# A change to a kernel

A Trainium2 kernel in raw Bass. Each change is traced through the code before it is run; then its result is given, and at the end why.

## The inputs

The reference program's inputs, by name, type and shape:

~~~text
x: float32 [32, 56, 128]
ctx_768: float32 [32, 1500, 96]
L0_attn_Wq: float32 [16, 8, 128]
L0_attn_Wk: float32 [4, 8, 128]
L0_attn_Wv: float32 [4, 8, 128]
L0_attn_Wp: float32 [128, 128]
L0_attn_bp: float32 [128]
L0_xattn_Wq: float32 [128, 512]
L0_xattn_Wk: float32 [96, 512]
L0_xattn_Wv: float32 [96, 512]
L0_xattn_Wo: float32 [512, 128]
L0_xattn_bo: float32 [128]
L0_ffn_gate_w: float32 [128, 8]
L0_ffn_w_gate: float32 [8, 128, 256]
L0_ffn_w_up: float32 [8, 128, 256]
L0_ffn_w_down: float32 [8, 256, 128]
L0_ffn_ws_gate: float32 [128, 256]
L0_ffn_ws_up: float32 [128, 256]
L0_ffn_ws_down: float32 [256, 128]
~~~

## The kernel

This version passes the check below. Parts that the changes do not touch are left out, as marked.

~~~python
from contextlib import ExitStack
import numpy as np
import concourse.bass as bass
from concourse import mybir
ALU = mybir.AluOpType
ACT = mybir.ActivationFunctionType
F32 = mybir.dt.float32
F32R = mybir.dt.float32r
BF16 = mybir.dt.bfloat16
U32 = mybir.dt.uint32
AX = mybir.AxisListType
B, T, C = 32, 56, 128
PT = 2 * T
PAIRS = B // 2
KV, CX = 1500, 96
KT, NT = 125, 12
CHUNK = 4 * KT
XH, XD = 8, 64
XR = XH * T
SH, SG, SJ, SD = 16, 4, 4, 8
EX, ED = 8, 256
FB = 448
NB = B * T // FB
PPB = FB // PT
EPS = 1e-5
S_SCALE = SD ** -0.5
X_SCALE = XD ** -0.5
MASKED = -1e30
MAX_ROW = 24
SIDE = [(0, "S8", "main"), (1, "S3", "second"), (2, "S3", "second"), (3, "S4", "second"),
        (5, "Y0", "post"), (6, "S5", "second"), (7, "Y1", "post"), (8, "S6", "second"),
        (9, "mrow", "main"), (10, "S7", "second"), (11, "Y2", "post"), (12, "S8", "second"),
        (13, "S0q", "first"), (14, "S0k", "first"), (15, "S1", "first"), (16, "S1", "first"),
        (17, "S1", "first"), (18, "S1", "first"), (19, "X2T", "post"), (20, "S2", "first"),
        (21, "mrow", "second"), (22, "S3", "first"), (23, "S3", "first")]
S0K_STEP = 14
S1_GROUP = {15: 0, 16: 1, 17: 2, 18: 3}
S3_GROUP = {22: 0, 23: 1, 1: 2, 2: 3}
Y_HEADS = {5: (0, 1, 2), 7: (3, 4, 5), 11: (6, 7)}
MAXIMA = {1: (0, 1), 2: (2, 3), 3: (4,), 4: (5, 6), 5: (7,), 6: (8, 9), 7: (10,), 8: (11,),
          13: (0, 1), 14: (2,), 15: (3, 4), 16: (5,), 17: (6, 7), 18: (8,), 19: (9, 10), 20: (11,)}
LOOP_FROM, LOOP_TO = 2, PAIRS - 2
def parts(i):
    if not isinstance(i, int):
        return {"main", "post", "second", "first"}
    return {name for name, lo, hi in (("main", 0, PAIRS), ("post", 1, PAIRS + 1),
                                      ("second", -1, PAIRS - 1), ("first", -2, PAIRS - 2))
            if lo <= i < hi}
def side_count(i, step):
    here = sum(1 for s, _, part in SIDE if s < step and part in parts(i))
    if not isinstance(i, int):
        return len(SIDE) * i + (side_count(LOOP_FROM, 0) - len(SIDE) * LOOP_FROM + here)
    return here + sum(1 for j in range(-2, i) for _, _, part in SIDE if part in parts(j))
def side_count_before(i, step):
    if isinstance(i, int):
        return side_count(i - 1, step)
    return side_count(i, 0) - sum(1 for s, _, _ in SIDE if s >= step)
SIDE_END = side_count(PAIRS + 1, 0)
SPLIT_STEPS = [(-2, 16), (-2, 23), (-1, 3)]
EXPERTS = (EX,) + tuple(range(EX))
UNITS = 2 * len(EXPERTS)
GATE_STEPS = 21
CONST_COLS = 128 + 3 + 2 * PT + EX
def bass_decoder_layer(nc, x_t, x_n, ctx_n, ctx_t, s_wq_t, s_wkv_t, s_wp_t, s_bias, x_wq_t, x_wk_t, x_wv_t,
                       x_wo, gate_w, w_gate, w_up, w_down, consts, out):
    with ExitStack() as ctx:
        def sb(name, shape, dt=F32):
            return ctx.enter_context(nc.sbuf_tensor(name, shape, dt))
        def ps(name, shape):
            return ctx.enter_context(nc.psum_tensor(name, shape, F32))
        def sem(name):
            return ctx.enter_context(nc.semaphore(name))
# ... lines 73 to 94 left out
        x_rows = x_all[0:PT, 0:PAIRS * C]
# ... lines 96 to 109 left out
        o_t = sb("o_t", [C, PT])
        r1 = sb("r1", [PT, C])
        st1 = sb("st1", [PT, 6])
        mv1 = sb("mv1", [PT, 2])
        rstd1 = sb("rstd1", [PT, 2])
        x1 = sb("x1", [PT, C])
        x1t = sb("x1t", [C, PT])
        ct_raw = sb("ct_raw", [128, 3, CHUNK])
        ct_hi = sb("ct_hi", [CX + 1, 2, 3 * CHUNK], F32R)
        ct_lo = sb("ct_lo", [CX, 2, 3 * CHUNK], F32R)
        v_raw = sb("v_raw", [128, NT * CX])
        v_raw_t = v_raw[0:KT, :].rearrange("p (t c) -> p t c", t=NT)
        v_hi = sb("v_hi", [KT, 2, NT, CX + 1], F32R)
        v_lo = sb("v_lo", [KT, 2, NT, CX], F32R)
        xq_hi = sb("xq_hi", [CX + 1, 2, XR], F32R)
        xq_lo = sb("xq_lo", [CX, 2, XR], F32R)
        mx = sb("mx", [PT, 4, 3])
        negm = sb("negm", [PT, 4])
        p_hi = [sb(f"p_hi{n}", [128, 2, XR], F32R) for n in range(3)]
        p_lo = [sb(f"p_lo{n}", [128, 2, XR], F32R) for n in range(3)]
        u_s = sb("u_s", [128, XH, PT])
        ry = sb("ry", [PT, 4])
        acc = sb("acc", [PT, C])
        st2 = sb("st2", [PT, 6])
        mv2 = sb("mv2", [PT, 2])
        rstd2 = sb("rstd2", [PT, 2])
        x2 = sb("x2", [PT, C])
        ct_flat = ct_raw[:, :, :].rearrange("p c n -> p (c n)")
        u_flat = u_s[:, :, :].rearrange("p h n -> p (h n)")
        p_flat = p_s[0:PT, :, :].rearrange("p g n -> p (g n)")
        silu_s = ct_flat[:, 0:2 * FB].rearrange("p (k n) -> p k n", k=2)
        lg_t = silu_s[0:EX, :, :]
        hid = v_raw[:, 0:2 * FB].rearrange("p (k n) -> p k n", k=2)
        wgt_b = u_flat[:, 0:2 * FB].rearrange("p (k n) -> p k n", k=2)
        y_t = m_pl[:, :, :].rearrange("p j n -> p (j n)")[:, 0:FB]
        wt_hl = ct_hi[0:2 * EX, :, :].rearrange("p c n -> p (c n)")[:, 0:B * T]
        sel = ct_lo[0:2 * EX, :, :].rearrange("p c n -> p (c n)")[:, 0:EX * 128].rearrange("p (e m) -> p e m", e=EX)
        gt = p_flat[:, 0:8 * PAIRS * EX].rearrange("p (k q e) -> p k q e", k=8, e=EX)
# ... lines 148 to 155 left out
        rstd3 = sb("rstd3", [PT, 2, PPB])
        wq_f = p_s[0:XD, :, :].rearrange("p g n -> p (g n)")[:, 0:XH * C].rearrange("p (h c) -> p h c", h=XH)
        wk_f = p_s[0:XD, :, :].rearrange("p g n -> p (g n)")[:, XH * C:XH * (C + CX)].rearrange("p (h c) -> p h c", h=XH)
        wv_f = u_flat[0:XD, 0:XH * CX].rearrange("p (h c) -> p h c", h=XH)
        wo_f = v_raw[0:XD, 0:XH * C].rearrange("p (h c) -> p h c", h=XH)
        ps_a = [ps(f"ps_a{n}", [128, 512]) for n in range(2)]
        ps_b = [ps(f"ps_b{n}", [128, 2, 512]) for n in range(2)]
        ps_u = ps("ps_u", [128, 512])
        side = ps("side", [128, 512])
        cst_ld, sw_ld, xw_ld, swp_ld, bias_ld, gw_ld, w_ld, xt_ld, xn_ld, v_ld, out_st = (sem(n) for n in (
            "cst_ld", "sw_ld", "xw_ld", "swp_ld", "bias_ld", "gw_ld", "w_ld", "xt_ld", "xn_ld", "v_ld", "out_st"))
        ct_ld = [sem(f"ct_ld{c}") for c in range(3)]
        zeroed, pads_set, masks_set, prod_full, qk_set, vo_set, w_hi_set, w_split = (sem(n) for n in (
            "zeroed", "pads_set", "masks_set", "prod_full", "qk_set", "vo_set", "w_hi_set", "w_split"))
        side_full, side_free = sem("side_full"), sem("side_free")
        rows_set = sem("rows_set")
        a_full, a_max, b_full, pv_done = (sem(n) for n in ("a_full", "a_max", "b_full", "pv_done"))
        exp_hi, exp_raw, plo_set = (sem(n) for n in ("exp_hi", "exp_raw", "plo_set"))
        negm_set, xq_hi_set, u_set = (sem(n) for n in ("negm_set", "xq_hi_set", "u_set"))
        cthi_set, ctlo_set, vhi_set, vlo_set = (sem(n) for n in ("cthi_set", "ctlo_set", "vhi_set", "vlo_set"))
        q_hi_set, k_hi_set, rl_set, st1_set, mv1_set, ve1_set, rstd1_set, x1_set, xr_set, xb_set = (sem(n) for n in (
            "q_hi_set", "k_hi_set", "rl_set", "st1_set", "mv1_set", "ve1_set", "rstd1_set", "x1_set", "xr_set", "xb_set"))
        ry_set, acc_set, st2_set, mv2_set, ve2_set, rstd2_set, x2_set, x2_kept, x2t_hi_set = (
            sem(n) for n in ("ry_set", "acc_set", "st2_set", "mv2_set", "ve2_set", "rstd2_set", "x2_set",
                             "x2_kept", "x2t_hi_set"))
        gw_hi_set, gw_lo_set, sel_set, lg_full, lg_set, gate_step, gate_exp, wt_full, wt_set = (sem(n) for n in (
            "gw_hi_set", "gw_lo_set", "sel_set", "lg_full", "lg_set", "gate_step", "gate_exp", "wt_full", "wt_set"))
        g_full, up_full, wb_full, wb_set, silu_set, weighted, hid_set, hid_hi_set, hid_lo_set, down_done = (
            sem(n) for n in ("g_full", "up_full", "wb_full", "wb_set", "silu_set", "weighted", "hid_set", "hid_hi_set",
                             "hid_lo_set", "down_done"))
        y_set, fin_full, fin_set, st3_set, mv3_set, ve3_set, rstd3_set, out_set = (sem(n) for n in (
            "y_set", "fin_full", "fin_set", "st3_set", "mv3_set", "ve3_set", "rstd3_set", "out_set"))
        def bits(ap):
            return ap.bitcast(F32)
        def over(ap, shape):
            return ap.broadcast_to(shape)
        def iterate(eng, body, first, loop_from, loop_to, last):
            for i in range(first, loop_from):
                body(i)
            with eng.Fori(loop_from, loop_to) as i:
                body(i)
            for i in range(loop_to, last):
                body(i)
        def exists(n, count=B, first=0):
            return not isinstance(n, int) or first <= n < count
        def wait(eng, s, n):
            if not isinstance(n, int) or n > 0:
                eng.wait_ge(s, n)
        def take_wait(eng):
            if eng is nc.vector:
                nc.vector.memset(spare[:, 0:1], 0.0)
            else:
                taken[0] = taken[0] % 31 + 1
                nc.gpsimd.tensor_tensor(spare[:, taken[0]:taken[0] + 1], eps[:, 0:1], eps[:, 0:1], ALU.add)
        block = ctx.enter_context(nc.Block())
        @block.sync
        def _(sp):
# ... lines 213 to 217 left out
            for dst, src in ((wq_f, x_wq_t), (wk_f, x_wk_t), (wv_f, x_wv_t), (wo_f, x_wo)):
                sp.dma_start(dst, src.rearrange("(h d) c -> d h c", h=XH)).then_inc(xw_ld, 16)
            for c in range(3):
                sp.dma_start(ct_raw[0:CX, c, :], ctx_t[0:CX, c * CHUNK:(c + 1) * CHUNK]).then_inc(ct_ld[c], 16)
# ... lines 222 to 227 left out
            def body(i):
                if isinstance(i, int) and i == -2:
                    sp.wait_ge(side_free, side_count(-2, S0K_STEP) + 1)
                    sp.dma_start(xt[:, :], x_t[:, PT:2 * PT]).then_inc(xt_ld, 16)
                    for n, src in ((1, w_up), (2, w_down)):
                        sp.wait_ge(w_split, n)
                        sp.dma_start(x_all[:, :], src).then_inc(w_ld, 16)
                    return
                for s in range(2):
                    n = 2 * i + s
                    if exists(n + 2, first=1):
                        wait(sp, ctlo_set, 3 * (n + 1) + 3)
                        sp.dma_start(ct_raw[0:CX, 2, :], ctx_t[bass.ds((n + 2) * CX, CX), 2 * CHUNK:3 * CHUNK])\
                          .then_inc(ct_ld[2], 16)
                    if s == 0 and exists(i + 2, PAIRS):
                        wait(sp, xr_set, i + 2)
                        sp.dma_start(xn[:, :], x_n[bass.ds((i + 2) * PT, PT), :]).then_inc(xn_ld, 16)
                    for c in range(2):
                        if exists(n + 3, first=1):
                            wait(sp, ctlo_set, 3 * (n + 2) + c + 1)
                            sp.dma_start(ct_raw[0:CX, c, :],
                                         ctx_t[bass.ds((n + 3) * CX, CX), c * CHUNK:(c + 1) * CHUNK])\
                              .then_inc(ct_ld[c], 16)
                        if c == 0 and exists(n + 2, first=1):
                            wait(sp, vlo_set, n + 2)
                            sp.dma_start(v_raw_t, ctx_n[bass.ds((n + 2) * KT, KT), :]
                                         .rearrange("p (t c) -> p t c", t=NT)).then_inc(v_ld, 16)
                    if s == 1 and exists(i + 3, PAIRS):
                        sp.wait_ge(side_free, side_count(i, S0K_STEP) + 1)
                        sp.dma_start(xt[:, :], x_t[:, bass.ds((i + 3) * PT, PT)]).then_inc(xt_ld, 16)
            iterate(sp, body, -2, LOOP_FROM, PAIRS - 3, PAIRS)
            def store(c):
                sp.wait_ge(out_set, PPB * (c + 1))
                sp.dma_start(out[bass.ds(c * FB, FB), :].rearrange("(q p) n -> p q n", p=PT),
                             out_s[:, :, :]).then_inc(out_st, 16)
# ... lines 263 to 265 left out
        def _(pe):
# ... lines 267 to 276 left out
            def maxima(n, s, k):
                chunk, rows = k // 4, k % 4
                if k == 0:
                    pe.wait_ge(xq_hi_set, n + 1)
                if rows == 0:
                    pe.wait_ge(cthi_set, 3 * n + chunk + 1)
                wait(pe, a_max, 12 * n + k - 1)
                mm(ps_a[k % 2][0:PT, 0:CHUNK], xq_hi[0:CX, s, rows * PT:(rows + 1) * PT],
                   ct_hi[0:CX, s, chunk * CHUNK:(chunk + 1) * CHUNK], start=True, stop=True).then_inc(a_full, 1)
            def scores(i, s, t):
                n, u = 2 * i + s, t // 2
                if t == 0:
                    pe.wait_ge(side_free, (side_count(i, 9) if s else side_count_before(i, 21)) + 1)
                if t == 0 and isinstance(i, int) and i == 0 and s == 0:
                    pe.wait_ge(qk_set, 1)
# ... lines 292 to 294 left out
                if t % 2 == 0:
                    wait(pe, plo_set, 6 * n + u - 1)
                dst = ps_b[u % 2][0:KT, t % 2, 0:XR]
                keys = slice(t * KT, (t + 1) * KT)
# ... lines 299 to 303 left out
            def sums(n, s, u, k):
# ... lines 305 to 307 left out
                if t == 0:
                    pe.wait_ge(vlo_set, n + 1)
                    wait(pe, u_set, n)
                mm(ps_u[0:CX + 1, 0:XR], v_hi[:, s, t, :], p_hi[u % 3][0:KT, k, :],
                   start=(t == 0), stop=False, skip_group_check=True)
# ... lines 313 to 318 left out
            def side_work(i, step, name):
                wait(pe, side_free, side_count(i, step))
                if name == "S0q":
                    pe.wait_ge(xt_ld, 16 * (i + 3))
# ... lines 323 to 382 left out
                elif name == "X2T":
                    pe.wait_ge(x2_set, i)
                    ins = nc.tensor.transpose(side[:, 0:PT], x2[:, :], ident[0:PT, 0:PT])
                ins.then_inc(side_full, 1)
# ... lines 387 to 403 left out
            iterate(pe, body, -2, LOOP_FROM, LOOP_TO, PAIRS + 1)
            pe.wait_ge(side_free, SIDE_END)
            pe.wait_ge(gw_lo_set, 1)
            for c in range(NB):
                wait(pe, lg_set, c - 1)
                if c == 0:
                    pe.wait_ge(a_max, 12 * B)
# ... lines 411 to 421 left out
            def weights_t():
                pe.wait_ge(gate_step, GATE_STEPS)
                for c in range(NB):
                    wait(pe, wt_set, c)
                    for q in range(PPB):
                        ins = nc.tensor.transpose(w_bank[0:2 * EX, q * PT:(q + 1) * PT], w_hl[:, c * PPB + q, :],
                                                  ident[0:PT, 0:PT])
                    ins.then_inc(wt_full, 1)
                pe.wait_ge(wt_set, NB)
            def expert(c, q):
# ... lines 432 to 434 left out
                if main:
# ... lines 436 to 439 left out
                    if e < EX and half == 0:
                        wait(pe, wb_set, EX * c + e)
                    for dst, w, used, full in ((ps_a[q % 2], wsp[0], silu_set, g_full),
                                               (ps_b[0][:, q % 2, :], wsp[1], hid_set, up_full)):
                        wait(pe, used, n - 1)
                        dst = dst[:, 0:FB]
                        mm(dst, w[0][:, cols], moving[0], start=True, stop=False)
# ... lines 447 to 451 left out
                if late:
# ... lines 453 to 456 left out
                    if r == 0:
                        wait(pe, y_set, c)
                    h_hi, h_lo = p_hi[r % 3][:, 0, :], p_lo[r % 3][:, 0, :]
                    dst = ps_u[:, 0:FB]
# ... lines 461 to 464 left out
                if q == 4 and exists(c, NB + 1, 1):
                    pe.wait_ge(y_set, c)
                    wait(pe, fin_set, c - 1)
                    for k in range(PPB):
                        ins = nc.tensor.transpose(fin_bank[:, k * C:(k + 1) * C], y_t[:, k * PT:(k + 1) * PT], ident)
                    ins.then_inc(fin_full, 1)
            def experts(c):
                for q in range(UNITS if exists(c, NB) else 8):
                    expert(c, q)
            iterate(pe, experts, 0, 2, NB, NB + 1)
        @block.scalar
        def _(act):
            act_f = nc.scalar.activation
            def copy(dst, src):
                return act_f(dst, src, ACT.Copy)
            act.wait_ge(prod_full, 1)
# ... lines 481 to 483 left out
            def split_weights(n):
                act.wait_ge(w_ld, 16 * (n + 1))
                copy(wsp[n][0][:, :], x_all[:, :]).then_inc(w_hi_set, 1)
            def exp_first(n, u):
                act.wait_ge(b_full, 6 * n + u + 1)
                wait(act, pv_done, 6 * n + u - 2)
                act_f(p_hi[u % 3][0:KT, :, :], ps_b[u % 2][0:KT, :, 0:XR], ACT.Exp, scale=X_SCALE).then_inc(exp_hi, 1)
            def exp_second(n, u):
                act.wait_ge(exp_hi, 6 * n + u + 1)
                b = ps_b[u % 2][0:KT, :, 0:XR]
                act_f(b, b, ACT.Exp, scale=X_SCALE).then_inc(exp_raw, 1)
            def side_work(i, step, name):
                if name in ("S4", "S6", "S1", "S2") or name[0] == "Y":
                    return
                act.wait_ge(side_full, side_count(i, step) + 1)
                if name == "S0q":
                    copy(q_hi[:, :], side[:, 0:SJ * PT]).then_inc(q_hi_set, 1)
                elif name == "S0k":
                    act_f(k_hi[:, :], side[:, 0:PT], ACT.Identity, bias=k_ones).then_inc(k_hi_set, 1)
                elif name == "S3":
                    act_f(p_s[0:PT, S3_GROUP[step], :], side[0:PT, 0:SJ * PT], ACT.Exp, scale=S_SCALE)\
                        .then_inc(side_free, 1)
                elif name == "S5":
                    copy(o_t[:, :], side[:, 0:PT]).then_inc(side_free, 1)
                elif name == "S7":
                    copy(x1t[:, :], side[:, 0:PT]).then_inc(side_free, 1)
                elif name == "S8":
                    copy(xq_hi[0:CX, 1 - step // 12, :], side[0:CX, 0:XR]).then_inc(xq_hi_set, 1)
                elif name == "mrow":
                    copy(xq_hi[CX:CX + 1, 1 - step // 12, :], side[CX:CX + 1, 0:XR]).then_inc(side_free, 1)
                elif name == "X2T":
                    copy(x2t[0][:, bass.ds((i - 1) * PT, PT)], side[:, 0:PT]).then_inc(x2t_hi_set, 1)
            def split_ct(n, s, c):
                act.wait_ge(ct_ld[c], 16 * (n + 1))
                wait(act, b_full, 6 * (n - 2) + 2 * c + 2)
                copy(ct_hi[0:CX, s, c * CHUNK:(c + 1) * CHUNK], ct_raw[0:CX, c, :]).then_inc(cthi_set, 1)
            def split_v(n, s, part):
                tiles = slice(part * 4, part * 4 + 4)
                if part == 0:
                    act.wait_ge(v_ld, 16 * (n + 1))
                    wait(act, pv_done, 6 * (n - 1))
                copy(v_hi[:, s, tiles, 0:CX], v_raw_t[:, tiles, :]).then_inc(vhi_set, 1)
            def save_sums(n, s):
                act.wait_ge(pv_done, 6 * (n + 1))
                copy(u_s[0:CX + 1, :, s * T:(s + 1) * T],
                     ps_u[0:CX + 1, 0:XR].rearrange("p (h t) -> p h t", h=XH)).then_inc(u_set, 1)
            def body(i):
                here = parts(i)
# ... lines 532 to 564 left out
            def expert(c, q):
                e, half = EXPERTS[q // 2], q % 2
                n = UNITS * c + q
                if exists(c, NB):
# ... lines 569 to 572 left out
                    act.wait_ge(g_full, n + 1)
                    wait(act, hid_set, n - 1)
                    act_f(silu_s[:, q % 2, :], ps_a[q % 2][:, 0:FB], ACT.Silu).then_inc(silu_set, 1)
                    if e < EX and half == 0:
                        act.wait_ge(wb_full, EX * c + e + 1)
                        wait(act, weighted, 2 * (EX * c + e - 1))
                        copy(wgt_b[:, e % 2, :], ps_b[1][:, 0, 0:FB]).then_inc(wb_set, 1)
                if exists(c, NB) if q else exists(c, NB + 1, 1):
                    r = (q - 1) % UNITS
                    act.wait_ge(hid_set, n)
                    wait(act, down_done, n - 3)
                    copy(p_hi[r % 3][:, 0, :], hid[:, r % 2, :]).then_inc(hid_hi_set, 1)
                if q == 3 and exists(c, NB + 1, 1):
                    act.wait_ge(down_done, UNITS * c)
                    wait(act, fin_full, c - 1)
                    copy(y_t, ps_u[:, 0:FB]).then_inc(y_set, 1)
            def experts(c):
                for q in range(UNITS if exists(c, NB) else 8):
                    expert(c, q)
            iterate(act, experts, 0, 2, NB, NB + 1)
        @block.vector
        def _(dve):
# ... lines 595 to 613 left out
            dve.wait_ge(gw_hi_set, 1)
            tt(gw_hl[1][:, :], gw[:, :], bits(gw_hl[0][:, :]), ALU.subtract).then_inc(gw_lo_set, 1)
            def split_weights(n):
                dve.wait_ge(w_hi_set, n + 1)
                tt(wsp[n][1][:, :], x_all[:, :], bits(wsp[n][0][:, :]), ALU.subtract).then_inc(w_split, 1)
            def maxima(n, k):
                dve.wait_ge(a_full, 12 * n + k + 1)
                nc.vector.tensor_reduce(mx[:, k % 4, k // 4:k // 4 + 1], ps_a[k % 2][0:PT, 0:CHUNK], AX.X,
                                        ALU.max).then_inc(a_max, 1)
                if k == 11:
                    dve.wait_ge(a_max, 12 * (n + 1))
                    nc.vector.tensor_reduce(negm[:, :], mx[:, :, :], AX.X, ALU.max, negate=True).then_inc(negm_set, 1)
            def probs_lo(n, u):
                dve.wait_ge(exp_raw, 6 * n + u + 1)
                tt(p_lo[u % 3][0:KT, :, :], ps_b[u % 2][0:KT, :, 0:XR], bits(p_hi[u % 3][0:KT, :, :]),
                   ALU.subtract).then_inc(plo_set, 1)
            def side_work(i, step, name):
                use = side_count(i, step)
                if name in ("S3", "S5", "S7", "mrow"):
                    return
                if name not in ("S0q", "S0k", "S8", "X2T"):
                    dve.wait_ge(side_full, use + 1)
                if name == "S0q":
                    dve.wait_ge(q_hi_set, i + 3)
                    stt(q_s[:, :], bits(q_hi[:, :]), q_part, side[:, 0:SJ * PT], ALU.mult, ALU.add)\
                        .then_inc(side_free, 1)
                elif name == "S0k":
                    dve.wait_ge(k_hi_set, i + 3)
                    stt(k_s[:, :], bits(k_hi[:, :]), k_part, side[:, 0:PT], ALU.mult, ALU.add)
                    cp(v_s[:, :, 0:SD], side[0:PT, 128:128 + SG * SD].rearrange("p (g d) -> p g d", g=SG))\
                        .then_inc(side_free, 1)
                elif name == "S1":
                    at = 32 * S1_GROUP[step] + MAX_ROW
                    nc.vector.tensor_reduce(m_pl[0:PT, :, at:at + 1],
                                            side[0:PT, 0:SJ * PT].rearrange("p (j n) -> p j n", j=SJ), AX.X, ALU.max,
                                            negate=True).then_inc(side_free, 1)
                elif name == "S2":
                    tt(q_m[:, :], side[:, 0:SJ * PT], bits(q_s[:, :]), ALU.add).then_inc(side_free, 1)
                elif name == "S4":
                    o = side[0:PT, 0:SH * (SD + 1)].rearrange("p (h d) -> p h d", h=SH)
                    nc.vector.reciprocal(rl_s[:, :], side[0:PT, SD:SH * (SD + 1):SD + 1]).then_inc(rl_set, 1)
                    dve.wait_ge(rl_set, i + 2)
                    tt(o_s[:, :].rearrange("p (h d) -> p h d", h=SH), o[:, :, 0:SD],
                       over(rl_s[:, :, None], [PT, SH, SD]), ALU.mult).then_inc(side_free, 1)
                elif name == "S6":
                    dve.wait_ge(xr_set, i + 2)
                    tt(r1[:, :], side[0:PT, 0:C], xr[:, :], ALU.add).then_inc(side_free, 1)
                    dve.wait_ge(side_free, use + 1)
                    nc.vector.bn_stats(st1[:, :], r1[:, :]).then_inc(st1_set, 1)
                    dve.wait_ge(st1_set, i + 2)
                    take_wait(nc.vector)
                    nc.vector.bn_aggr(mv1[:, :], st1[:, :]).then_inc(mv1_set, 1)
                elif name == "S8":
                    buffer = 1 - step // 12
                    dve.wait_ge(xq_hi_set, 2 * i + step // 12 + 2)
                    tt(xq_lo[:, buffer, :], side[0:CX, 0:XR], bits(xq_hi[0:CX, buffer, :]), ALU.subtract)\
                        .then_inc(side_free, 1)
                elif name[0] == "Y":
                    heads = Y_HEADS[step]
                    if step == 5:
                        dve.wait_ge(xb_set, i)
                        wait(dve, x2_set, i - 1)
                    nc.vector.reciprocal(ry[:, 0:len(heads)], side[0:PT, C:len(heads) * (C + 1):C + 1])\
                        .then_inc(ry_set, 1)
                    dve.wait_ge(ry_set, 3 * (i - 1) + list(Y_HEADS).index(step) + 1)
                    for k, h in enumerate(heads):
                        ins = stt(acc[:, :], side[0:PT, k * (C + 1):k * (C + 1) + C], ry[:, k:k + 1],
                                  x_rows[:, bass.ds((i - 1) * C, C)] if h == 0 else acc[:, :], ALU.mult, ALU.add)
                        if k < len(heads) - 1:
                            ins.then_inc(acc_set, 1)
                            dve.wait_ge(acc_set, 5 * (i - 1) + {5: 0, 7: 2, 11: 4}[step] + k + 1)
                    ins.then_inc(side_free, 1)
                    dve.wait_ge(side_free, use + 1)
                elif name == "X2T":
                    dve.wait_ge(x2t_hi_set, i)
                    cols = bass.ds((i - 1) * PT, PT)
                    tt(x2t[1][:, cols], side[:, 0:PT], bits(x2t[0][:, cols]), ALU.subtract).then_inc(side_free, 1)
            def body(i):
                here = parts(i)
                for step in range(24):
                    s, t = step // 12, step % 12
                    if isinstance(i, int) and (i, step) in SPLIT_STEPS:
                        split_weights(SPLIT_STEPS.index((i, step)))
                    if t % 2 == 0:
                        if step == 0 and "post" in here:
                            probs_lo(2 * i - 1, 5)
                        elif step and "main" in here:
                            probs_lo(2 * i + (step - 1) // 12, (t // 2 - 1) % 6)
                    for at, name, part in SIDE:
                        if at == step and part in here:
                            side_work(i, step, name)
                    if step == 9 and "second" in here:
                        dve.wait_ge(rstd1_set, i + 2)
                        wait(dve, xb_set, i + 1)
                        ts(x1[:, :], r1[:, :], mv1[:, 0:1], rstd1[:, 1:2], ALU.subtract, ALU.mult).then_inc(x1_set, 1)
                    if step == 12 and "post" in here:
                        nc.vector.bn_stats(st2[:, :], acc[:, :]).then_inc(st2_set, 1)
                        dve.wait_ge(st2_set, i)
                        take_wait(nc.vector)
                        nc.vector.bn_aggr(mv2[:, :], st2[:, :]).then_inc(mv2_set, 1)
                    if step == 14 and "post" in here:
                        dve.wait_ge(rstd2_set, i)
                        wait(dve, x2_kept, i - 1)
                        ts(x2[:, :], acc[:, :], mv2[:, 0:1], rstd2[:, 1:2], ALU.subtract, ALU.mult).then_inc(x2_set, 1)
                    if ("second" if s else "main") in here:
                        for k in MAXIMA.get(step, ()):
                            maxima(2 * i + s + 1, k)
            iterate(dve, body, -2, LOOP_FROM, LOOP_TO, PAIRS + 1)
            steps = [0]
            def step(ins):
                steps[0] += 1
                ins.then_inc(gate_step, 1)
                dve.wait_ge(gate_step, steps[0])
            tt(sel, over(ident[0:2 * EX, 0:EX, None], [2 * EX, EX, 128]),
               over(ident[0:2 * EX, EX:2 * EX, None], [2 * EX, EX, 128]), ALU.add).then_inc(sel_set, 1)
            dve.wait_ge(side_full, SIDE_END + 1)
            logits = side[0:PT, 0:PAIRS * EX].rearrange("p (q e) -> p q e", q=PAIRS)
            full = [PT, PAIRS, EX]
            step(nc.vector.tensor_reduce(g1[:, 0, :], logits, AX.X, ALU.max, negate=True))
            step(tt(gt[:, 0, :, :], logits, over(g1[:, 0, :, None], full), ALU.add))
            dve.wait_ge(gate_exp, 1)
            step(nc.vector.tensor_reduce(g1[:, 1, :], gt[:, 1, :, :], AX.X, ALU.add))
            step(nc.vector.reciprocal(g1[:, 2, :], g1[:, 1, :]))
            step(tt(gt[:, 2, :, :], gt[:, 1, :, :], over(g1[:, 2, :, None], full), ALU.mult))
            for q in range(PAIRS):
                ins = nc.vector.max(gt[:, 3, q, :], gt[:, 2, q, :])
            step(ins)
            for q in range(PAIRS):
# ... lines 742 to 757 left out
            def expert(c, q):
                e = EXPERTS[q // 2]
                n = UNITS * c + q
                if exists(c, NB):
# ... lines 762 to 765 left out
                    dve.wait_ge(up_full, n + 1)
                    wait(dve, hid_lo_set, n - 1)
                    tt(hid[:, q % 2, :], silu_s[:, q % 2, :], ps_b[0][:, q % 2, 0:FB], ALU.mult).then_inc(hid_set, 1)
                if exists(c, NB) if q else exists(c, NB + 1, 1):
                    r = (q - 1) % UNITS
# ... lines 771 to 773 left out
                if q == 5 and exists(c, NB + 1, 1):
                    dve.wait_ge(fin_full, c)
                    tt(fin[:, :, :].rearrange("p q n -> p (q n)"), ps_b[1][0:PT, 1, :],
                       x_rows[:, bass.ds((c - 1) * PPB * C, PPB * C)], ALU.add).then_inc(fin_set, 1)
                    dve.wait_ge(fin_set, c)
                    for k in range(PPB):
                        ins = nc.vector.bn_stats(st3[:, k, :], fin[:, k, :])
                    ins.then_inc(st3_set, 1)
                    dve.wait_ge(st3_set, c)
                    take_wait(nc.vector)
                    for k in range(PPB):
                        ins = nc.vector.bn_aggr(mv3[:, k, :], st3[:, k, :])
                    ins.then_inc(mv3_set, 1)
                if q == 7 and exists(c, NB + 1, 1):
                    dve.wait_ge(rstd3_set, c)
                    wait(dve, out_st, 16 * (c - 1))
                    for k in range(PPB):
                        ts(out_s[:, k, :], fin[:, k, :], mv3[:, k, 0:1], rstd3[:, 1, k:k + 1],
                           ALU.subtract, ALU.mult).then_inc(out_set, 1)
            def experts(c):
                for q in range(UNITS if exists(c, NB) else 8):
                    expert(c, q)
            iterate(dve, experts, 0, 2, NB, NB + 1)
        @block.gpsimd
        def _(pool):
            ptt, pcp, fill = nc.gpsimd.tensor_tensor, nc.gpsimd.tensor_copy, nc.gpsimd.memset
            for ap, value in ((wq_pad[:, :, :, :], 0.0), (wk_pad[:, :, :], 0.0), (m_pl[:, :, :], 0.0),
                              (v_s[:, :, :], 1.0), (eps[:, :], EPS), (nhalf[:, :], -0.5),
                              (vo_prod[0:CX, :, C:C + 1], 0.0), (bits(v_hi[:, :, :, CX:CX + 1]), 1.0)):
                fill(ap, value).then_inc(zeroed, 1)
            pool.wait_ge(zeroed, 8)
            def split_ct(n, s, c):
                cols = slice(c * CHUNK, (c + 1) * CHUNK)
                pool.wait_ge(cthi_set, 3 * n + c + 1)
                ptt(ct_lo[:, s, cols], ct_raw[0:CX, c, :], bits(ct_hi[0:CX, s, cols]), ALU.subtract)\
                    .then_inc(ctlo_set, 1)
            def split_v(n, s, part):
                tiles = slice(part * 4, part * 4 + 4)
                pool.wait_ge(vhi_set, 3 * n + part + 1)
                ins = ptt(v_lo[:, s, tiles, :], v_raw_t[:, tiles, :], bits(v_hi[:, s, tiles, 0:CX]), ALU.subtract)
                if part == 2:
                    ins.then_inc(vlo_set, 1)
            def rstd(out2, var, n, ve_set, done):
                width = out2[0].shape[-1]
                ptt(out2[0], var, eps[0:PT, 0:width], ALU.add).then_inc(ve_set, 1)
                pool.wait_ge(ve_set, n)
                ptt(out2[1], out2[0], nhalf[0:PT, 0:width], ALU.pow).then_inc(done, 1)
            def body(i):
                here = parts(i)
                for step in range(0 if isinstance(i, int) and i == -2 else 24):
                    s, t = step // 12, step % 12
                    n = 2 * i + s
                    if t == 0 and exists(n + 1):
                        split_ct(n + 1, 1 - s, 2)
                    if t in (4, 8) and exists(n + 2):
                        split_ct(n + 2, s, t // 4 - 1)
                    if t in (5, 7, 10) and exists(n + 1):
                        split_v(n + 1, 1 - s, (5, 7, 10).index(t))
                    if step == 3 and "second" in here:
                        if isinstance(i, int) and i == -1:
                            pool.wait_ge(bias_ld, 16)
                        pool.wait_ge(xn_ld, 16 * (i + 2))
                        wait(pool, mv1_set, i + 1)
                        ptt(xr[:, :], xn[:, :], bias2[:, 0, :], ALU.add).then_inc(xr_set, 1)
                    if step == 8 and "second" in here:
                        pool.wait_ge(mv1_set, i + 2)
                        rstd((rstd1[:, 0:1], rstd1[:, 1:2]), mv1[:, 1:2], i + 2, ve1_set, rstd1_set)
                    if step == 11 and "second" in here:
                        if isinstance(i, int) and i == -1:
                            pool.wait_ge(w_split, 3)
                        pool.wait_ge(x1_set, i + 2)
                        ptt(x_rows[:, bass.ds((i + 1) * C, C)], x1[:, :], bias2[:, 1, :], ALU.add).then_inc(xb_set, 1)
                    if step == 13 and "post" in here:
                        pool.wait_ge(mv2_set, i)
                        rstd((rstd2[:, 0:1], rstd2[:, 1:2]), mv2[:, 1:2], i, ve2_set, rstd2_set)
                    if step == 15 and "post" in here:
                        pool.wait_ge(x2_set, i)
                        take_wait(nc.gpsimd)
                        pcp(x_rows[:, bass.ds((i - 1) * C, C)], x2[:, :]).then_inc(x2_kept, 1)
            iterate(pool, body, -2, LOOP_FROM, LOOP_TO, PAIRS + 1)
            def expert(c, q):
                e, half = EXPERTS[q // 2], q % 2
                if exists(c, NB) and e < EX:
                    pool.wait_ge(silu_set, UNITS * c + q + 1)
                    pool.wait_ge(wb_set, EX * c + e + 1)
                    ptt(silu_s[:, q % 2, :], silu_s[:, q % 2, :], wgt_b[:, e % 2, :], ALU.mult).then_inc(weighted, 1)
                if q == 6 and exists(c, NB + 1, 1):
                    pool.wait_ge(mv3_set, c)
                    rstd((rstd3[:, 0, :], rstd3[:, 1, :]), mv3[:, :, 1], c, ve3_set, rstd3_set)
            def experts(c):
                for q in range(UNITS if exists(c, NB) else 8):
                    expert(c, q)
            iterate(pool, experts, 0, 2, NB, NB + 1)
def constants():
    cst = np.zeros((128, CONST_COLS), np.float32)
# ... lines 869 to 880 left out
def kernel(**inputs):
# ... lines 882 to 907 left out
    for name, value in arrays.items():
        value = np.ascontiguousarray(value)
        feeds["in_" + name] = value
        args.append(nc.dram_tensor("in_" + name, value.shape, mybir.dt.from_np(value.dtype), kind="ExternalInput").ap())
    out = nc.dram_tensor("out", (B * T, C), F32, kind="ExternalOutput").ap()
# ... lines 913 to 916 left out
~~~

## The check

Each version is built for the chip and then run in the instruction-level simulator with its race detector on. The run must end, and the outputs must be finite and agree with the reference within bounds. A version can fail by a data race, a semaphore race, a deadlock, NaN or inf, wrong values, a read of memory that it has not written, or a refusal by the build. The simulator fills memory that was never written with NaN and refuses most reads of bytes that still belong to an earlier tile. The race detector takes semaphore waits and drains, with what follows from them, as order. Queue order serves between TensorE's matmuls and transposes, except in the row-tile case below; on another engine it does not order a compute instruction's write after an earlier compute instruction's read, whatever the distance. It also counts as data races, when nothing orders them, two engines on one PSUM bank and 32-partition quadrant, reads included; two matmuls from different row tiles of one tiling mode into one bank and quadrant; and two Pool instructions in which different Q7 cores both read or both write the same 16 partitions, the cores being counted from each operand's start partition. A wait on an engine's compute instruction covers its earlier compute instructions. Most reads of SBUF or PSUM bytes last written under another tensor's name are refused, padding included.

## Change 1, to the kernel above

~~~diff
--- before.py
+++ after.py
@@ -29,16 +29,16 @@
 MAX_ROW = 24
 SIDE = [(0, "S8", "main"), (1, "S3", "second"), (2, "S3", "second"), (3, "S4", "second"),
         (5, "Y0", "post"), (6, "S5", "second"), (7, "Y1", "post"), (8, "S6", "second"),
-        (9, "mrow", "main"), (10, "S7", "second"), (11, "Y2", "post"), (12, "S8", "second"),
+        (9, "mrow", "main"), (10, "Y2", "post"), (11, "S7", "second"), (12, "S8", "second"),
         (13, "S0q", "first"), (14, "S0k", "first"), (15, "S1", "first"), (16, "S1", "first"),
         (17, "S1", "first"), (18, "S1", "first"), (19, "X2T", "post"), (20, "S2", "first"),
         (21, "mrow", "second"), (22, "S3", "first"), (23, "S3", "first")]
 S0K_STEP = 14
 S1_GROUP = {15: 0, 16: 1, 17: 2, 18: 3}
 S3_GROUP = {22: 0, 23: 1, 1: 2, 2: 3}
-Y_HEADS = {5: (0, 1, 2), 7: (3, 4, 5), 11: (6, 7)}
-MAXIMA = {1: (0, 1), 2: (2, 3), 3: (4,), 4: (5, 6), 5: (7,), 6: (8, 9), 7: (10,), 8: (11,),
-          13: (0, 1), 14: (2,), 15: (3, 4), 16: (5,), 17: (6, 7), 18: (8,), 19: (9, 10), 20: (11,)}
+Y_HEADS = {5: (0, 1, 2), 7: (3, 4, 5), 10: (6, 7)}
+MAXIMA = {1: (0, 1), 2: (2, 3), 3: (4, 5), 4: (6,), 5: (7, 8), 6: (9,), 7: (10, 11),
+          13: (0, 1), 14: (2,), 15: (3,), 16: (4,), 17: (5, 6), 18: (7,), 19: (8, 9), 20: (10, 11)}
 LOOP_FROM, LOOP_TO = 2, PAIRS - 2
 def parts(i):
     if not isinstance(i, int):
@@ -129,6 +129,7 @@
         p_lo = [sb(f"p_lo{n}", [128, 2, XR], F32R) for n in range(3)]
         u_s = sb("u_s", [128, XH, PT])
         ry = sb("ry", [PT, 4])
+        y_h = sb("y_h", [PT, XH, C])
         acc = sb("acc", [PT, C])
         st2 = sb("st2", [PT, 6])
         mv2 = sb("mv2", [PT, 2])
@@ -175,8 +176,8 @@
         cthi_set, ctlo_set, vhi_set, vlo_set = (sem(n) for n in ("cthi_set", "ctlo_set", "vhi_set", "vlo_set"))
         q_hi_set, k_hi_set, rl_set, st1_set, mv1_set, ve1_set, rstd1_set, x1_set, xr_set, xb_set = (sem(n) for n in (
             "q_hi_set", "k_hi_set", "rl_set", "st1_set", "mv1_set", "ve1_set", "rstd1_set", "x1_set", "xr_set", "xb_set"))
-        ry_set, acc_set, st2_set, mv2_set, ve2_set, rstd2_set, x2_set, x2_kept, x2t_hi_set = (
-            sem(n) for n in ("ry_set", "acc_set", "st2_set", "mv2_set", "ve2_set", "rstd2_set", "x2_set",
+        ry_set, y_summed, st2_set, mv2_set, ve2_set, rstd2_set, x2_set, x2_kept, x2t_hi_set = (
+            sem(n) for n in ("ry_set", "y_summed", "st2_set", "mv2_set", "ve2_set", "rstd2_set", "x2_set",
                              "x2_kept", "x2t_hi_set"))
         gw_hi_set, gw_lo_set, sel_set, lg_full, lg_set, gate_step, gate_exp, wt_full, wt_set = (sem(n) for n in (
             "gw_hi_set", "gw_lo_set", "sel_set", "lg_full", "lg_set", "gate_step", "gate_exp", "wt_full", "wt_set"))
@@ -627,6 +628,11 @@
                 dve.wait_ge(exp_raw, 6 * n + u + 1)
                 tt(p_lo[u % 3][0:KT, :, :], ps_b[u % 2][0:KT, :, 0:XR], bits(p_hi[u % 3][0:KT, :, :]),
                    ALU.subtract).then_inc(plo_set, 1)
+            def statistics(src, st, mv, n, st_set, mv_set):
+                nc.vector.bn_stats(st[:, :], src[:, :]).then_inc(st_set, 1)
+                dve.wait_ge(st_set, n)
+                take_wait(nc.vector)
+                nc.vector.bn_aggr(mv[:, :], st[:, :]).then_inc(mv_set, 1)
             def side_work(i, step, name):
                 use = side_count(i, step)
                 if name in ("S3", "S5", "S7", "mrow"):
@@ -658,11 +664,6 @@
                 elif name == "S6":
                     dve.wait_ge(xr_set, i + 2)
                     tt(r1[:, :], side[0:PT, 0:C], xr[:, :], ALU.add).then_inc(side_free, 1)
-                    dve.wait_ge(side_free, use + 1)
-                    nc.vector.bn_stats(st1[:, :], r1[:, :]).then_inc(st1_set, 1)
-                    dve.wait_ge(st1_set, i + 2)
-                    take_wait(nc.vector)
-                    nc.vector.bn_aggr(mv1[:, :], st1[:, :]).then_inc(mv1_set, 1)
                 elif name == "S8":
                     buffer = 1 - step // 12
                     dve.wait_ge(xq_hi_set, 2 * i + step // 12 + 2)
@@ -670,20 +671,14 @@
                         .then_inc(side_free, 1)
                 elif name[0] == "Y":
                     heads = Y_HEADS[step]
+                    first, count = heads[0], len(heads)
                     if step == 5:
-                        dve.wait_ge(xb_set, i)
-                        wait(dve, x2_set, i - 1)
-                    nc.vector.reciprocal(ry[:, 0:len(heads)], side[0:PT, C:len(heads) * (C + 1):C + 1])\
-                        .then_inc(ry_set, 1)
+                        wait(dve, y_summed, 4 * (i - 1))
+                    nc.vector.reciprocal(ry[:, 0:count], side[0:PT, C:count * (C + 1):C + 1]).then_inc(ry_set, 1)
                     dve.wait_ge(ry_set, 3 * (i - 1) + list(Y_HEADS).index(step) + 1)
-                    for k, h in enumerate(heads):
-                        ins = stt(acc[:, :], side[0:PT, k * (C + 1):k * (C + 1) + C], ry[:, k:k + 1],
-                                  x_rows[:, bass.ds((i - 1) * C, C)] if h == 0 else acc[:, :], ALU.mult, ALU.add)
-                        if k < len(heads) - 1:
-                            ins.then_inc(acc_set, 1)
-                            dve.wait_ge(acc_set, 5 * (i - 1) + {5: 0, 7: 2, 11: 4}[step] + k + 1)
-                    ins.then_inc(side_free, 1)
-                    dve.wait_ge(side_free, use + 1)
+                    tt(y_h[:, first:first + count, :],
+                       side[0:PT, 0:count * (C + 1)].rearrange("p (h c) -> p h c", h=count)[:, :, 0:C],
+                       over(ry[:, 0:count, None], [PT, count, C]), ALU.mult).then_inc(side_free, 1)
                 elif name == "X2T":
                     dve.wait_ge(x2t_hi_set, i)
                     cols = bass.ds((i - 1) * PT, PT)
@@ -703,15 +698,16 @@
                         if at == step and part in here:
                             side_work(i, step, name)
                     if step == 9 and "second" in here:
+                        dve.wait_ge(side_free, side_count(i, 8) + 1)
+                        statistics(r1, st1, mv1, i + 2, st1_set, mv1_set)
+                    if step == 10 and "second" in here:
                         dve.wait_ge(rstd1_set, i + 2)
                         wait(dve, xb_set, i + 1)
                         ts(x1[:, :], r1[:, :], mv1[:, 0:1], rstd1[:, 1:2], ALU.subtract, ALU.mult).then_inc(x1_set, 1)
-                    if step == 12 and "post" in here:
-                        nc.vector.bn_stats(st2[:, :], acc[:, :]).then_inc(st2_set, 1)
-                        dve.wait_ge(st2_set, i)
-                        take_wait(nc.vector)
-                        nc.vector.bn_aggr(mv2[:, :], st2[:, :]).then_inc(mv2_set, 1)
-                    if step == 14 and "post" in here:
+                    if step == 15 and "post" in here:
+                        dve.wait_ge(y_summed, 4 * i)
+                        statistics(acc, st2, mv2, i, st2_set, mv2_set)
+                    if step == 16 and "post" in here:
                         dve.wait_ge(rstd2_set, i)
                         wait(dve, x2_kept, i - 1)
                         ts(x2[:, :], acc[:, :], mv2[:, 0:1], rstd2[:, 1:2], ALU.subtract, ALU.mult).then_inc(x2_set, 1)
@@ -835,7 +831,7 @@
                         pool.wait_ge(xn_ld, 16 * (i + 2))
                         wait(pool, mv1_set, i + 1)
                         ptt(xr[:, :], xn[:, :], bias2[:, 0, :], ALU.add).then_inc(xr_set, 1)
-                    if step == 8 and "second" in here:
+                    if step == 9 and "second" in here:
                         pool.wait_ge(mv1_set, i + 2)
                         rstd((rstd1[:, 0:1], rstd1[:, 1:2]), mv1[:, 1:2], i + 2, ve1_set, rstd1_set)
                     if step == 11 and "second" in here:
@@ -843,10 +839,19 @@
                             pool.wait_ge(w_split, 3)
                         pool.wait_ge(x1_set, i + 2)
                         ptt(x_rows[:, bass.ds((i + 1) * C, C)], x1[:, :], bias2[:, 1, :], ALU.add).then_inc(xb_set, 1)
-                    if step == 13 and "post" in here:
+                    if step == 12 and "post" in here:
+                        pool.wait_ge(side_free, side_count(i, 10) + 1)
+                        for k, half in enumerate((4, 2, 1)):
+                            ptt(y_h[:, 0:half, :], y_h[:, 0:half, :], y_h[:, half:2 * half, :], ALU.add)\
+                                .then_inc(y_summed, 1)
+                            pool.wait_ge(y_summed, 4 * (i - 1) + k + 1)
+                        wait(pool, x2_set, i - 1)
+                        ptt(acc[:, :], y_h[:, 0, :], x_rows[:, bass.ds((i - 1) * C, C)], ALU.add)\
+                            .then_inc(y_summed, 1)
+                    if step == 15 and "post" in here:
                         pool.wait_ge(mv2_set, i)
                         rstd((rstd2[:, 0:1], rstd2[:, 1:2]), mv2[:, 1:2], i, ve2_set, rstd2_set)
-                    if step == 15 and "post" in here:
+                    if step == 16 and "post" in here:
                         pool.wait_ge(x2_set, i)
                         take_wait(nc.gpsimd)
                         pcp(x_rows[:, bass.ds((i - 1) * C, C)], x2[:, :]).then_inc(x2_kept, 1)
~~~

### Trace

1. Hunks in order.
 - `SIDE`: Y2 moves from step 11 to 10 and S7 from 10 to 11. `Y_HEADS` key becomes 10. `MAXIMA` is redistributed.
 - New SBUF tensor `y_h` [112, 8, 128] F32, 4096 bytes per partition.
 - Semaphore `acc_set` is replaced by `y_summed`, so the number of semaphores is unchanged.
 - A `statistics` helper. The S6 statistics move to DVE step 9, `x1` to step 10, the `st2`/`mv2` statistics to step 15, `x2` to step 16.
 - The Y work becomes reciprocal plus one multiply into `y_h`. The waits on `xb_set`, `x2_set`, `acc_set` and own `side_free` go.
 - Pool: `rstd1` at step 9, a new tree sum into `acc` at step 12, `rstd2` at step 15, the `x2` copy at step 16.

2. Counts of the side bank. Do the swapped entries break `side_count`? Both steps lie below 12 and above 9. `side_count(i, 9)`, `side_count_before(i, 21)` and the S0K step 14 keep their values. Y2 in "post" and S7 in "second" are counted per part, so `SIDE_END` is unchanged. The symbolic formula holds for i = 2..13, where all parts are present.

3. `MAXIMA`. Main: 0,1 | 2,3 | 4,5 | 6 | 7,8 | 9 | 10,11, twelve values. Second: 0,1 | 2 | 3 | 4 | 5,6 | 7 | 8,9 | 10,11, twelve. PE waits `a_max` at 12n+k-1, two banks deep. For a pair (k, k+1), k+1 needs values through k-1, which belong to an earlier step, so a pair does not wait on itself. Chunk 2 (k=8) now comes at main step 5. Pool's `split_ct(n + 1, 1 - s, 2)` at t=0 already consumes that `cthi_set`, so it is not produced late. `negm` for k=11 is set at step 7, ahead of mrow at 9. The PE loop that issues these is left out.

4. New chain S6 → statistics → `x1` → S7. DVE step 9 waits `side_free` at `side_count(i, 8) + 1`, S6's own increment, so `r1` has landed. `mv1_set` lets Pool step 9 run, then `rstd1_set`, then DVE step 10, then PE S7 at step 11 (its wait is left out). Can this close a cycle through ACT? DVE step 10 begins with `probs_lo(2i, 4)`, needing ACT's exponentials of unit 4 before ACT blocks on S7 at step 11. The old `negm` was made at DVE step 8 after `probs_lo(2i, 3)`, and ACT's mrow at step 9 depended on it, so unit 3 ran before ACT's side work of step 9. The next unit is one two-step period later, before side work of step 11. No cycle appears in the printed lines; the ACT body is left out.

5. Reuse of `r1`, `st1`, `mv1` next trip. `x1` reads `r1` and `mv1`, then increments `x1_set`. Pool waits on that at step 11, then increments `xr_set` at step 3 of the next trip. DVE waits `xr_set` before S6 writes `r1`. `st1` and `mv1` follow on the same wait.

6. Reuse of `ry`. The removed `dve.wait_ge(side_free, use + 1)` used to stand between the last read of `ry` and the next reciprocal. Queue order on DVE does not order that write. Is it open? Y1's DVE work starts with `dve.wait_ge(side_full, use + 1)`. PE issued that fill after `wait(pe, side_free, side_count(i, step))`, which includes Y0's multiply. The read is therefore ordered through PE. The same closes Y1 to Y2 and Y2 to the next Y0.

7. `y_h` writes. Heads 0..2, 3..5, 6..7 cover 0..7, so every byte is written under its own name before Pool reads it. For i=1, `wait(dve, y_summed, 0)` is skipped and there is no older reader; for i=2 the wait is 4, for i=16 it is 60, the end of the previous trip's sums. Shapes: output [112,3,128], `side[0:PT, 0:387]` viewed as [112,3,129] and cut to 128, `ry` broadcast. One PSUM input and one SBUF input is legal for VectorE.

8. Pool step 12 at trip i. It waits `side_free` at `side_count(i, 10) + 1`, which is Y2's multiply and covers Y0 and Y1 on the same engine. Sums: half=4 in place with `y_summed` 4(i-1)+1, then half=2 and half=1, each followed by a wait. The Trainium skill's GPSIMD reference says consecutive Pool instructions do not order the cores; here each dependent read follows a semaphore wait, and every operand starts at partition 0. All operands are SBUF, as Pool needs.

9. `x_rows` read by the last sum. DVE used to wait `xb_set, i`; the wait went, and Pool gained the read. Column i-1 was written by Pool at trip i-2, step 11. For i < 16 Pool's `x1_set` wait at trip i-1 covers it, since DVE waited `xb_set` first. At i=16, trip 15 has no "second", so that path is missing. Is it a race? Before the read, Pool waits `y_summed` 61, 62 and 63 on its own later instructions. A wait on an engine's compute instruction covers its earlier compute instructions, so the write from trip 14 is included. Closed there too.

10. `acc`. It is overwritten after `wait(pool, x2_set, i - 1)`, and `x2` is the last reader of the old value. DVE reads at step 15 after `y_summed` ≥ 4i. At i=1 the increments 1..4 give 4, and at i=16 they give 64. `x_rows[i-1]` is overwritten at step 16 after `x2_set`, itself after `y_summed` 4i, so the read precedes the write.

11. `st2`, `mv2`, `rstd2`, `x2`. The aggregate's read of `st2` passes through `mv2_set` to Pool and `rstd2_set` back to DVE. `mv2`'s last read increments `x2_set`, which Pool waits on before the next sums. `rstd2` is rewritten after Pool's earlier `x2_set` wait. `x2` has `x2_kept` and the side chain for the PE read; X2T at step 19 follows step 16.

12. Progress of DVE step 15. It waits on Pool step 12, where `split_ct(n + 1, ...)` comes first. The old DVE step 14 already waited on Pool step 13, past that same split. Pool step 15 waits `mv2_set` from DVE step 15 and DVE step 16 waits `rstd2_set`, in that order on both sides. Pool step 16 waits `x2_set` afterwards. For i=16 "post" alone remains and the chain is the same. For i=-2 Pool runs no steps and DVE has no "second".

13. Space: the total cannot be formed, since several allocations are left out; growth is 4 KiB. The sum is reassociated in fp32 only.

14. Weighing: no fault is found in the printed lines. The riskiest access is Pool's read of `x_rows` at i=16 without `xb_set`, closed by `pool.wait_ge(y_summed, 4 * (i - 1) + k + 1)`. Next is the reuse of `ry`, closed by the `side_full` wait. What remains is the left-out ACT and PE bodies and space. The forecast is a pass.

Verdict before the run: it passes the check (chance of passing: 85 in 100).

### Result

The version passed the check.

## Why change 1 passed

A near version failed with a data race:

~~~text
RaceCondition: Single-core race (core 0)
READ(r1) without proper synchronization with prior op WRITE(r1) which is DVE instruction #28, but this READ is only synchronized with DVE instructions through #27.
Prior Instruction I-4357 : DVE TensorTensor wait:S[xr_set]>=1 out=[dt.float32@r1_set:[[128, 112], [1, 128]]] in=[dt.float32@side_set:[[512, 112], [1, 128]], dt.float32@xr_set:[[128, 112], [1, 128]]] op=AluOpType.add  update:S[side_free]++1
Current Instruction I-4358 : DVE BNStats out=[dt.float32@st1_set:[[6, 112], [1, 6]]] in=[dt.float32@r1_set:[[128, 112], [1, 128]]]  update:S[st1_set]++1
~~~

From that version to this one:

~~~diff
--- before.py
+++ after.py
@@ -699,4 +699,5 @@
                             side_work(i, step, name)
                     if step == 9 and "second" in here:
+                        dve.wait_ge(side_free, side_count(i, 8) + 1)
                         statistics(r1, st1, mv1, i + 2, st1_set, mv1_set)
                     if step == 10 and "second" in here:
~~~

The likeliest break is the new distance between S6 and its statistics. S6 writes `r1` with `tt(r1[:, :], side[0:PT, 0:C], xr[:, :], ALU.add).then_inc(side_free, 1)`. The change removes `dve.wait_ge(side_free, use + 1)` there and moves the read into `statistics(r1, st1, mv1, ...)` at step 9. The moved line `dve.wait_ge(side_free, side_count(i, 8) + 1)` waits for that same increment, since S6 is the entry at step 8.

The near version lacks only this line. Its message names the write I-4357 (TensorTensor, DVE #28, waiting `xr_set` >= 1, so i = -1) and the read I-4358 (BNStats), ordered only through #27. No DVE work is printed between them in that trip, because "main" is absent; in the other trips `MAXIMA` now has no entry 8 either.

The rule comes from the message, and the Trainium skill's VectorE page agrees: the DRAIN does not make a same-engine read-after-write safe, and a stale tail was measured on trn2 for `tensor_copy`. BNStats on a chip is not run.

The other moved orders hold too: `y_summed` waits separate the Pool sums and cover the earlier `x_rows` write, and the next `side_full` wait covers the `ry` read.

The trace in hindsight. The forecast was right. Step 4 decided it: it tied `side_count(i, 8) + 1` to "S6's own increment", the line whose absence the near run reports. Steps 6, 8, 9 and 10 close the other dropped waits; recounted, 387 columns, waits 4 and 60, and 61, 62, 63 at i = 16 all agree.



The deadlock half of step 4 rests on the left-out ACT body, step 3 partly on the left-out PE loop and on where that ACT body makes `cthi_set`, and step 13 could form no space total. The pass settles those for the build and the simulator, not for the chip. The closing step ranked the `x_rows` read as riskiest, while the near run failed at `r1`.

To carry over. When a change moves a VectorE read away from the VectorE instruction that wrote its input, check that a wait that covers the write, such as one on the writer's own increment, or an explicit drain still stands between the two, and recount the semaphore value of a moved wait at the new place.
